# A change to a kernel

A Trainium2 kernel in raw Bass. Each change is traced through the code before it is run; then its result is given, and at the end why.

## The inputs

From the reference program:

~~~python
kernel_name = 'mk_gnn_ffn_d4_gnn_r16_923d71'
~~~

The reference program's inputs, by name, type and shape:

~~~text
x: float32 [625, 512]
src: int32 [10000]
dst: int32 [10000]
edge_attr_128: float32 [10000, 128]
node_vec1: float32 [625, 1]
L0_gnn_eps: float32 []
L0_gnn_W1: float32 [512, 1024]
L0_gnn_b1: float32 [1024]
L0_gnn_g1: float32 [1024]
L0_gnn_be1: float32 [1024]
L0_gnn_W2: float32 [1024, 512]
L0_gnn_b2: float32 [512]
L0_gnn_g2: float32 [512]
L0_gnn_be2: float32 [512]
L0_ffn_router_w: float32 [512, 8]
L0_ffn_w1: float32 [8, 512, 128]
L0_ffn_b1: float32 [8, 128]
L0_ffn_w2: float32 [8, 128, 512]
L0_ffn_b2: float32 [8, 512]
L0_ffn_gamma: float32 [8, 512]
L0_ffn_beta: float32 [8, 512]
L1_gnn_We: float32 [3, 128, 512]
L1_gnn_be: float32 [3, 512]
L1_gnn_eps: float32 [3]
L1_gnn_W1: float32 [3, 512, 512]
L1_gnn_b1: float32 [3, 512]
L1_gnn_W2: float32 [3, 512, 512]
L1_gnn_b2: float32 [3, 512]
L1_gnn_gamma: float32 [3, 512]
L1_gnn_beta: float32 [3, 512]
L1_gnn_Wf: float32 [512, 512]
L1_gnn_bf: float32 [512]
L1_ffn_w_gating: float32 [512, 6]
L1_ffn_gamma: float32 [512]
L1_ffn_w1: float32 [6, 512, 128]
L1_ffn_w2: float32 [6, 128, 512]
L2_gnn_f_w1: float32 [64, 16]
L2_gnn_f_b1: float32 [16]
L2_gnn_f_w2: float32 [16, 16]
L2_gnn_f_b2: float32 [16]
L2_gnn_s1_w: float32 [4, 16, 512]
L2_gnn_s1_b: float32 [4, 512]
L2_gnn_b1_w: float32 [4, 16, 512]
L2_gnn_b1_b: float32 [4, 512]
L2_gnn_wq: float32 [4, 512, 512]
L2_gnn_bq: float32 [4, 512]
L2_gnn_wk: float32 [4, 512, 512]
L2_gnn_bk: float32 [4, 512]
L2_gnn_wv: float32 [4, 512, 512]
L2_gnn_bv: float32 [4, 512]
L2_gnn_wo: float32 [4, 512, 512]
L2_gnn_bo: float32 [4, 512]
L2_gnn_s2_w: float32 [4, 16, 512]
L2_gnn_s2_b: float32 [4, 512]
L2_gnn_b2_w: float32 [4, 16, 512]
L2_gnn_b2_b: float32 [4, 512]
L2_gnn_m_w1: float32 [4, 512, 512]
L2_gnn_m_b1: float32 [4, 512]
L2_gnn_m_w2: float32 [4, 512, 512]
L2_gnn_m_b2: float32 [4, 512]
L2_ffn_router_w: float32 [64, 512]
L2_ffn_bias_corr: float32 [64]
L2_ffn_Wg: float32 [64, 512, 160]
L2_ffn_Wu: float32 [64, 512, 160]
L2_ffn_Wd: float32 [64, 160, 512]
L2_ffn_sWg: float32 [512, 512]
L2_ffn_sWu: float32 [512, 512]
L2_ffn_sWd: float32 [512, 512]
L3_gnn_W1: float32 [512, 512]
L3_gnn_b1: float32 [512]
L3_gnn_W2: float32 [512, 512]
L3_gnn_b2: float32 [512]
L3_ffn_gate_w: float32 [512, 8]
L3_ffn_gate_b: float32 [8]
L3_ffn_w1: float32 [8, 512, 1024]
L3_ffn_b1: float32 [8, 1024]
L3_ffn_w2: float32 [8, 1024, 512]
L3_ffn_b2: float32 [8, 512]
~~~

## The kernel

This version passes the check below. Parts that the changes do not touch are left out, as marked.

~~~python
import concourse.bass as bass
from concourse import mybir
from contextlib import ExitStack
F32 = mybir.dt.float32
BF16 = mybir.dt.bfloat16
I32 = mybir.dt.int32
U32 = mybir.dt.uint32
ALU = mybir.AluOpType
ACT = mybir.ActivationFunctionType
AX = mybir.AxisListType
N, E, D = 625, 10000, 512
R = 125
T = N // R
EC = E // R
HF = 313
NP = 2 * HF
KD = D // 128
NSLOT = 84
# ... lines 19 to 24 left out
    def mark(self, ins):
        ins.then_inc(self.sem, 1)
        self.n += 1
    def wait(self):
        self.engine.wait_ge(self.sem, self.n)
    def link(self, ins):
        self.mark(ins)
        self.wait()
class Ring:
    def __init__(self, readers, sems, slots):
        self.readers, self.sems, self.slots = readers, sems, slots
    def slot(self, j):
        return j % self.slots
# ... lines 38 to 45 left out
def halves(columns):
    return columns.rearrange("p (a n) -> p a n", a=2)
def matmul_rows(nc, out, lhs, rhs, nk):
    for k in range(nk):
        last = nc.tensor.matmul(out, lhs(k), rhs(k), start=(k == 0), stop=(k == nk - 1))
    return last
# ... lines 52 to 65 left out
def layer_norm_dve(nc, dve, b, chain, s, src, dst, eps_col=0, pre=None):
# ... lines 67 to 75 left out
    for t in range(T):
        nc.vector.tensor_scalar(dst[:, t, :], src[:, t, :], b.mv[0:R, t, 0:1], b.rstd[0:R, t:t + 1],
                                ALU.subtract, ALU.mult).then_inc(s["xn_ready"], 1)
def layer_norm_act(nc, act, b, s, eps):
    act.wait_ge(s["stats_ready"], 1)
    nc.scalar.activation(b.std[0:R, 0:T], b.var[0:R, 0:T], ACT.Sqrt, bias=eps).then_inc(s["std_ready"], 1)
def transposes_pe(nc, pe, b, s, src, ready, banks=(6, 7), identity=None):
    for t in range(T):
        if ready is not None:
            pe.wait_ge(ready, t + 1)
        if t >= 2:
            pe.wait_ge(s["xt_ready"], t - 1)
        for k in range(KD):
            last = nc.tensor.transpose(b.ps[:, banks[t % 2], k * R:(k + 1) * R],
                                       src[:, t, k * 128:(k + 1) * 128], b.ident[0:R, 0:R])
        last.then_inc(s["transposed"], 1)
def transposes_act(nc, act, b, s, dst, banks=(6, 7)):
    for t in range(T):
        act.wait_ge(s["transposed"], t + 1)
        nc.scalar.activation(dst[:, :, t * R:(t + 1) * R],
                             b.ps[:, banks[t % 2], 0:KD * R].rearrange("p (k n) -> p k n", k=KD),
                             ACT.Copy).then_inc(s["xt_ready"], 1)
# ... lines 98 to 125 left out
def gather_attributes(nc, pool, p, b, A, slots):
    for t in slots:
        if t >= GATHER_RING:
            pool.wait_ge(p.attr_in[t % GATHER_RING], 16 * (t // GATHER_RING))
        nc.gpsimd.indirect_dma_start(raw_slot(b, t), None, A["edge_attr_128"],
                                     bass.IndirectOffsetOnAxis(ap=b.slot_edge[:, t:t + 1], axis=0))\
            .then_inc(p.attr_in[t % GATHER_RING], 16)
def edges_block(nc, p, b, A):
# ... lines 134 to 138 left out
    p.g0_weights, p.f0_rows, p.f0_w1, p.f0_w2, p.f0_gamma = p.sems("g0_weights", "f0_rows", "f0_w1_in", "f0_w2_in",
                                                                  "f0_gamma_in")
    G, NG, NB = 10, EC // 10, T
    KR, RG, RR, LG = 6, 4, 3, 4
    groups = NSLOT // RG
    qt = b.QT[:, :, :].rearrange("p k n -> p (k n)")
    hf = b.H[:, :, :].rearrange("p t d -> p (t d)")
    def chunk(g):
        at = 8192 + 3968 * (g % 2)
        return (b.W[0:R, at:at + 128 * G].rearrange("p (j n) -> p j n", j=G),
                b.W[0:R, at + 128 * G:at + (128 + NSLOT) * G].rearrange("p (j n) -> p j n", j=G),
                b.W[0:R, at + 2128:at + 2128 + 2 * NSLOT * G].rearrange("p (j f n) -> p j f n", j=G, f=2))
    key_hot = [hf[:, 320 * u:320 * (u + 1)].bitcast(BF16) for u in range(KR)]
    zeros = hf[0:1, 1920:2176].bitcast(BF16)
# ... lines 153 to 162 stand in the diff
            sp.dma_start(b.idx_int[0:R, 0, :], A["src"]).then_inc(s["idx_in"], 16)
            sp.dma_start(b.idx_int[0:R, 1, :], A["dst"]).then_inc(s["idx_in"], 16)
            sp.dma_start(b.X[0:R, :, :], A["x"].rearrange("p (t d) -> p t d", t=T)).then_inc(s["x_in"], 16)
            sp.dma_start(b.cols[:, :], A["cols"]).then_inc(s["cols_in"], 16)
# ... lines 167 to 170 left out
            sp.dma_start(b.router[:, 0:32], A["L0_ffn_router_w"]).then_inc(p.f0_rows, 16)
            sp.dma_start(b.RB[0:8, 0:512], A["L0_ffn_beta"]).then_inc(p.f0_rows, 16)
            for i in range(3):
                sp.dma_start(b.RB[32 * i:32 * i + 8, 512:1024], A["L0_ffn_b2"]).then_inc(p.f0_rows, 16)
            sp.wait_ge(s["cols_in"], 32)
        @block.gpsimd
        def _(pool):
# ... lines 178 to 184 left out
            nc.gpsimd.memset(b.eps5[:, :], 1e-5).then_inc(s["pool_done"], 1)
            nc.gpsimd.memset(b.ident[:, :], 0.0).then_inc(s["ones_set"], 1)
            pool.wait_ge(s["ones_set"], 2)
            nc.gpsimd.affine_select(out=b.ident[:, :], in_=b.ident[:, :], compare_op=ALU.not_equal, fill=1.0,
                                    base=0, pattern=[[-1, 128]], channel_multiplier=1).then_inc(s["pool_done"], 1)
            nc.gpsimd.memset(b.RB[0:96, 512:1024], 0.0).then_inc(s["row_zero"], 1)
            nc.gpsimd.memset(zeros, 0.0).then_inc(s["zeros_ready"], 1)
            nc.gpsimd.memset(b.XT[:, :, :], 0.0).then_inc(s["pool_done"], 1)
            nc.gpsimd.memset(b.CNT[:, :, N:NP], 0.0).then_inc(s["pool_done"], 1)
# ... lines 194 to 200 stand in the diff
            pe.wait_ge(s["tiles_hot"], 1)
            pe.wait_ge(s["constants"], 2)
            hot = b.tile_hot[0:R, :, :].rearrange("p k j -> p (k j)")
            nc.tensor.matmul(b.ps[0:R, 0, 0:NB * EC], b.tri[0:R, 0:R], hot, start=True, stop=True)
            nc.tensor.matmul(b.ps[0:R, 1, 0:NB * EC], b.ones[0:R, 0:R], hot, start=True, stop=True)\
                .then_inc(s["summed"], 1)
            for g in range(NG):
                place_hot, _, fields = chunk(g)
                pe.wait_ge(s["hot_ready"], g + 1)
                for j in range(G):
                    last = nc.tensor.matmul(b.ps[:, 2, 0:2 * NSLOT], place_hot[:, j, :],
                                            fields[:, j, :, :].rearrange("p f n -> p (f n)"),
                                            start=(g == 0 and j == 0), stop=(g == NG - 1 and j == G - 1))
# ... lines 214 to 236 stand in the diff
        @block.vector
        def _(dve):
            c = Chain(dve, s["chain"])
# ... lines 240 to 305 left out
            for g in range(NG):
# ... lines 307 to 313 left out
                c.link(v.tensor_tensor(place_hot, b.iota[0:R, 0:128].unsqueeze(1).to_broadcast([R, G, 128]),
                                       q_of[:, j0:j1].unsqueeze(2).to_broadcast([R, G, 128]), ALU.is_equal))
                c.mark(v.tensor_tensor(fields[:, :, 0, :], slot_hot, key[:, j0:j1].unsqueeze(2).to_broadcast(wide),
                                       ALU.mult))
                v.tensor_tensor(fields[:, :, 1, :], slot_hot, b.eid[0:R, j0:j1].unsqueeze(2).to_broadcast(wide),
                                ALU.mult).then_inc(s["hot_ready"], 1)
            c.link(v.memset(b.slot_tile[0:R, :], 0.0))
            for k in range(NB):
                c.link(v.scalar_tensor_tensor(b.slot_tile[0:R, :], b.iota[0:R, 0:NSLOT], b.few[0:R, 3, k:k + 1],
# ... lines 323 to 333 stand in the diff
                c.mark(v.bn_stats(b.stats[0:R, t, :], b.X[0:R, t, :]))
            c.wait()
            for t in range(T):
# ... lines 337 to 340 left out
            f0, f1, f2 = (b.slot_float[:, i, :] for i in range(3))
            dve.wait_ge(s["sorted_mm"], NG)
            c.mark(v.tensor_copy(i0, b.ps[:, 2, 0:NSLOT]))
            v.tensor_copy(b.slot_edge[:, :], b.ps[:, 2, NSLOT:2 * NSLOT]).then_inc(s["edge_ready"], 1)
# ... lines 345 to 360 left out
            for t in range(NSLOT):
                if t >= KR:
                    dve.wait_ge(s["count_mm"], t - KR + 1)
                v.tensor_scalar(key_hot[t % KR], b.iota[:, :], b.slot_key[:, t:t + 1], None, ALU.is_equal)\
                    .then_inc(s["key_hot"], 1)
# ... lines 366 to 368 left out
                if 2 <= t < 2 + T:
                    k = t - 2
                    v.tensor_scalar(b.XN[0:R, k, :], b.X[0:R, k, :], b.mv[0:R, k, 0:1], b.rstd[0:R, k:k + 1],
# ... lines 372 to 379 stand in the diff
            act.wait_ge(s["stats_ready"], 1)
            nc.scalar.activation(b.std[0:R, 0:T], b.var[0:R, 0:T], ACT.Sqrt, bias=b.eps5[0:R, :])\
                .then_inc(s["std_ready"], 1)
            def distances(g):
                if g >= 2:
                    act.wait_ge(s["row_hot"], g - 1)
                for a in range(RG):
                    nc.scalar.activation(near[g % 2][:, a, :], b.iota[:, 0:R], ACT.Abs,
                                         bias=b.slot_near[:, RG * g + a:RG * g + a + 1]).then_inc(s["near"], 1)
            act.wait_ge(s["unpacked"], 1)
            distances(0)
            for g in range(groups):
                if g + 1 < groups:
                    distances(g + 1)
                act.wait_ge(s["near"], RG * (g + 1))
                if g >= RR:
                    act.wait_ge(s["count_mm"], RG * (g - RR + 1))
                nc.scalar.activation(row_hot[g % RR], near[g % 2], ACT.Relu, scale=-1.0, bias=1.0)\
# ... lines 398 to 407 stand in the diff
    groups = [list(range(G * g, G * (g + 1))) for g in range(NSLOT // G)]
    with nc.Block(no_gpsimd_drain=True) as block:
        def wait_stored(engine, g):
            engine.wait_ge(s["stored_dve" if g % 2 else "stored_act"], g // 2 + 1)
        @block.tensor
        def _(pe):
            for u in range(GATHER_RING):
                pe.wait_ge(p.attr_in[u], 16 * len(range(u, NSLOT, GATHER_RING)))
# ... lines 416 to 433 left out
def l0_gnn_block(nc, p, b, A):
# ... lines 435 to 437 left out
    H1, H2 = 2 * D // 128, D // 128
    W1 = b.W[:, 0:4096].rearrange("p (k n) -> p k n", k=KD)
    W2 = b.W[:, 4096:8192].rearrange("p (k n) -> p k n", k=H1)
    C = b.col_of
    with nc.Block(no_gpsimd_drain=True) as block:
        @block.sync
        def _(sp):
            gamma = b.KT[:, :, :].rearrange("p k n -> p (k n)")[:, 0:2048]
            sp.dma_start(gamma, A["L0_ffn_gamma"][2048:4096].partition_broadcast(128)).then_inc(p.f0_gamma, 16)
            sp.wait_ge(s["mm"], H2 + H1)
            sp.dma_start(b.W[:, 0:4096], A["L0_ffn_w1"]).then_inc(p.f0_w1, 16)
            sp.wait_ge(s["mm"], H2 + H1 + H2)
# ... lines 450 to 459 stand in the diff
            v = nc.vector
            c.mark(v.tensor_scalar(b.eps_col[0:R, :], b.eps_col[0:R, :], 1.0, None, ALU.add))
            for t in range(T):
                c.link(v.tensor_copy(b.P[0:R, t, :], b.CNT[0:R, t, :]))
                v.scalar_tensor_tensor(b.P[0:R, t, t * R:(t + 1) * R], b.ident[0:R, 0:R], b.eps_col[0:R, 0:1],
                                       b.CNT[0:R, t, t * R:(t + 1) * R], ALU.mult, ALU.add).then_inc(s["cnt_ready"], 1)
            def batch_norm(buf, nm, g, be, done_jobs, n):
                for m in range(nm):
                    dve.wait_ge(s["act"], done_jobs + m + 1)
                    c.mark(v.bn_stats(b.bn_st[:, m, 0, :], buf[:, m, 0:HF]))
                    c.link(v.bn_stats(b.bn_st[:, m, 1, :], buf[:, m, HF:N]))
                    c.link(v.bn_aggr(b.bn_mv[:, m, :], b.bn_st[:, m, :, :].rearrange("p a c -> p (a c)")))
                v.tensor_copy(b.bn_var[:, 0:nm], b.bn_mv[:, 0:nm, 1]).then_inc(s["bn_var"], 1)
                dve.wait_ge(s["bn_std"], n)
                c.link(v.reciprocal(b.bn_scale[:, 0:nm], b.bn_std[:, 0:nm]))
                c.link(v.tensor_tensor(b.bn_scale[:, 0:nm], b.bn_scale[:, 0:nm], b.cols[:, g:g + nm], ALU.mult))
# ... lines 476 to 481 stand in the diff
                dve.wait_ge(s["out_t"], t + 1)
                dve.wait_ge(s["sum_ready"], t + 1)
                v.tensor_tensor(b.X[0:R, t, :], b.H[0:R, t, :], b.ps[0:R, t % 4, :], ALU.add).then_inc(s["dve"], 1)
        @block.tensor
        def _(pe):
            for m in range(H2):
# ... lines 488 to 494 left out
                last.then_inc(s["mm"], 1)
            pe.wait_ge(p.g0_weights, 32)
            for m in range(H1):
                ring.acquire(pe, H2 + m)
                if m == 0:
                    ring.wait_read(pe, H2 - 1)
                matmul_columns(nc, b.slot(ring.slot(H2 + m)), 128, lambda k: W1[:, k, m * 128:(m + 1) * 128],
                               lambda k: b.XT[:, k, :], KD).then_inc(s["mm"], 1)
            for m in range(H2):
# ... lines 504 to 511 left out
                last.then_inc(s["mm"], 1)
            for t in range(T):
                if t >= 4:
                    pe.wait_ge(s["dve"], t - 3)
                for k in range(KD):
                    if t == 0:
                        pe.wait_ge(s["bn_done"], H1 + k + 1)
# ... lines 519 to 522 left out
        def _(act):
            for m in range(H2):
                act.wait_ge(s["mm"], m + 1)
                nc.scalar.activation(halves(b.XT[:, m, :]), b.slot(ring.slot(m))[:, :, 0:HF], ACT.Copy)\
                    .then_inc(s["act"], 1)
            for m in range(H1 + H2):
                j = H2 + m
                act.wait_ge(s["mm"], j + 1)
                buf, mm, col = (b.HT, m, C["b1"] + m) if m < H1 else (b.QT, m - H1, C["b2"] + m - H1)
                if m == H1:
                    act.wait_ge(s["mm"], j + 1)
                nc.scalar.activation(halves(buf[:, mm, :]), b.slot(ring.slot(j))[:, :, 0:HF], ACT.Identity,
                                     bias=b.cols[:, col:col + 1]).then_inc(s["act"], 1)
                if m == H1 - 1 or m == H1 + H2 - 1:
# ... lines 537 to 542 left out
                    for q in range(nm):
                        nc.scalar.activation(buf[:, q, :], buf[:, q, :], ACT.Relu, scale=b.bn_scale[:, q:q + 1],
                                             bias=b.bn_bias[:, q:q + 1]).then_inc(s["bn_done"], 1)
def experts_top2(nc, dve, act_unused, c, b, logits, out, s, count):
# ... lines 547 to 567 left out
    c.link(v.reduce_sum(b.few[0:R, 1, 0:T], b.gate_tmp[0:R, :, 0:8], AX.X))
    c.link(v.reciprocal(b.few[0:R, 2, 0:T], b.few[0:R, 1, 0:T]))
    v.tensor_tensor(out, b.gate_tmp[0:R, :, 0:8], b.few[0:R, 2, 0:T].unsqueeze(2).to_broadcast([R, T, 8]),
                    ALU.mult).then_inc(s["gates_ready"], 1)
def experts_top2_act(nc, act, b, s):
    act.wait_ge(s["logits_shifted"], 1)
    nc.scalar.activation(b.gate_tmp[0:R, :, 0:8], b.gate_tmp[0:R, :, 0:8], ACT.Exp).then_inc(s["gates_exp"], 1)
# ... lines 575 to 589 stand in the diff
        @block.sync
        def _(sp):
            sp.dma_start(half[0], A["L0_ffn_gamma"][0:2048].partition_broadcast(128)).then_inc(p.f0_gamma, 16)
        @block.vector
        def _(dve):
# ... lines 595 to 625 stand in the diff
                    if e:
                        if t == 0:
                            dve.wait_ge(s["affine"], e)
                    dve.wait_ge(s["y_read"], j + 1)
# ... lines 630 to 634 left out
                v.tensor_copy(b.var[0:R, 0:T], b.mv2[0:R, e % 2, :, 1]).then_inc(s["var_ready"], 1)
            def affine(e):
                dve.wait_ge(s["std_e"], e + 1)
                sc, bi = b.aff[0:R, e % 2, 0, :], b.aff[0:R, e % 2, 1, :]
                if e >= 2:
                    dve.wait_ge(s["normed"], T * (e - 1))
                c.link(v.reciprocal(sc, b.std[0:R, 0:T]))
                c.link(v.tensor_tensor(sc, sc, b.gates[0:R, :, e], ALU.mult))
# ... lines 643 to 654 stand in the diff
            for e in range(NE):
# ... lines 656 to 701 stand in the diff
                    j = e * T + t
# ... lines 703 to 727 stand in the diff
                    act.wait_ge(s["affine"], e)
# ... lines 729 to 742 stand in the diff
        @block.vector
        def _(dve):
            layer_norm_dve(nc, dve, b, Chain(dve, s0["chain"]), s0, b.X[0:R, :, :], b.H[0:R, :, :])
        @block.scalar
        def _(act):
            layer_norm_act(nc, act, b, s0, b.eps5[0:R, :])
# ... lines 749 to 752 left out
    sm = semaphores(p, "g1m", "chain", "agg_act", "agg_dve", "transposed", "xt_ready", "mm", "act", "dve", "relu",
# ... lines 754 to 767 left out
    with nc.Fori(0, 3) as layer:
        with nc.Block() as block:
            @block.sync
            def _(sp):
# ... lines 772 to 779 left out
                for t in range(T):
                    sp.wait_ge(se["hb_ready"], t + 1)
                    sp.dma_start(hb[t * R:(t + 1) * R, :], b.V[0:R, t, :]).then_inc(se["hb_stored"], 16)
# ... lines 783 to 788 left out
            def _(pool):
                pool.wait_ge(se["hb_stored"], 16 * T)
                for t in range(NSLOT):
                    if t >= GR:
                        pool.wait_ge(se["sum_mm"], t - GR + 1)
                    nc.gpsimd.indirect_dma_start(
                        edges[t % GR], None, hb,
                        bass.IndirectOffsetOnAxis(ap=b.slot_src[:, t:t + 1], axis=0)).then_inc(arrived[t % GR], 16)
            @block.tensor
            def _(pe):
# ... lines 799 to 807 left out
                for k in range(T):
                    nc.tensor.matmul(sums[:, k * D:(k + 1) * D], eps_eye, b.H[0:R, k, :], start=True, stop=False,
                                     skip_group_check=True)
                for t in range(NSLOT):
                    off = pe.value_load(b.slot_off[0:1, t:t + 1], min_val=0, max_val=(T - 1) * D)
# ... lines 813 to 816 left out
                    nc.tensor.matmul(sums[:, bass.ds(off, D)], hot[t % HR], edges[t % GR], start=False, stop=False,
                                     skip_group_check=True).then_inc(se["sum_mm"], 1)
                for k in range(T):
                    nc.tensor.matmul(sums[:, k * D:(k + 1) * D], zeros[:, 0:R], zeros[:, 0:D], start=False, stop=True,
                                     skip_group_check=True)
# ... lines 822 to 849 left out
        with nc.Block(no_gpsimd_drain=True) as block:
# ... lines 851 to 875 left out
            def _(act):
# ... lines 877 to 880 left out
                for m in range(KD):
                    act.wait_ge(s["mm"], m + 1)
                    nc.scalar.activation(halves(b.HT[:, m, :]), b.slot(ring.slot(m))[:, :, 0:HF], ACT.Relu,
                                         bias=b.lcols[:, m:m + 1]).then_inc(s["act"], 1)
# ... lines 885 to 936 left out
    NE = 6
# ... lines 938 to 1015 left out
                v.tensor_tensor(b.H[0:R, t, :], b.H[0:R, t, :], b.RB[0:R, 0:512], ALU.mult).then_inc(s["scaled"], 1)
# ... lines 1017 to 1051 left out
def l2_start_block(nc, p, b, A):
# ... lines 1053 to 1057 left out
    C = b.col_of
# ... lines 1059 to 1061 left out
    with nc.Block(no_gpsimd_drain=True) as block:
# ... lines 1063 to 1104 left out
        def _(act):
# ... lines 1106 to 1113 left out
            nc.scalar.activation(halves(hid), b.slot(0)[0:16, :, 0:HF], ACT.Silu,
                                 bias=b.cols[0:16, C["f_b1"]:C["f_b1"] + 1]).then_inc(s["h1"], 1)
            act.wait_ge(s["cond_mm"], 1)
            act.wait_ge(s["ones"], 1)
            nc.scalar.activation(halves(b.GT[0:16, :]), b.slot(1)[0:16, :, 0:HF], ACT.Identity,
                                 bias=b.cols[0:16, C["f_b2"]:C["f_b2"] + 1]).then_inc(s["cond"], 1)
# ... lines 1120 to 1138 left out
def l2_gnn_blocks(nc, p, b, A):
# ... lines 1140 to 1152 left out
    with nc.Fori(0, 4) as layer:
# ... lines 1154 to 1157 left out
        with nc.Block(no_gpsimd_drain=True) as block:
# ... lines 1159 to 1202 left out
            def _(act):
# ... lines 1204 to 1206 left out
                for m in range(NH):
                    j = NH + m
                    act.wait_ge(s["mm"], j + 1)
                    nc.scalar.activation(halves(b.KT[:, m, :]), b.slot(ring.slot(j))[:, :, 0:HF], ACT.Identity,
                                         bias=b.lcols[:, 4 + m:5 + m]).then_inc(s["act"], 1)
# ... lines 1212 to 1285 left out
                    v.tensor_tensor(b.H[0:R, t, :], b.H[0:R, t, :], b.XN[0:R, t, :], ALU.add).then_inc(s["added"], 1)
# ... lines 1287 to 1312 left out
        with nc.Block(no_gpsimd_drain=True) as block:
# ... lines 1314 to 1328 left out
                    v.tensor_tensor(b.H[0:R, t, :], b.H[0:R, t, :], b.V[0:R, t, :], ALU.add).then_inc(s["added"], 1)
# ... lines 1330 to 1343 left out
            def _(act):
                layer_norm_act(nc, act, b, s, b.eps5[0:R, :])
                transposes_act(nc, act, b, s, b.XT)
                for m in range(KD):
                    act.wait_ge(s["mm"], m + 1)
                    nc.scalar.activation(halves(b.HT[:, m, :]), b.slot(ring2.slot(m))[:, :, 0:HF], ACT.Relu,
                                         bias=b.lcols[:, 8 + m:9 + m]).then_inc(s["act"], 1)
# ... lines 1351 to 1358 left out
    NE, NG, TG, K = 64, 8, 4, 6
# ... lines 1360 to 1463 left out
                v.tensor_tensor(b.X[0:R, t, :], b.X[0:R, t, :], b.ps[0:R, t, :], ALU.add).then_inc(s["added"], 1)
# ... lines 1465 to 1467 left out
def route_block(nc, p, b, tag, r, hot, gates):
    NE, K, NS = r.ne, r.k, r.ns
# ... lines 1470 to 1482 left out
    before = scratch(0, (T + 1) * NE).rearrange("p (t e) -> p t e", t=T + 1)
    places = scratch(384, T * NE).rearrange("p (t e) -> p t e", t=T)
    pick = scratch(704, T * NE).rearrange("p (t e) -> p t e", t=T)
# ... lines 1486 to 1578 left out
def route_pool(nc, pool, b, s, r, U, arrived, scattered, transposed, scaled):
    NS = r.ns
# ... lines 1581 to 1637 left out
def l2_routed_blocks(nc, p, b, A, r):
    HE, HC = 160, 80
    NS, WR, GR, YR = r.ns, 7, 8, 4
# ... lines 1641 to 1824 left out
def l3_ffn_block(nc, p, b, A):
    NE = 8
    s = semaphores(p, "f3", "chain", "loaded", "stats_ready", "std_ready", "xn_ready", "transposed", "xt_ready", "logits",
             "logits_shifted", "gates_exp", "gates_ready", "gates_t", "gt_ready", "b2_mm", "b2_added")
    with nc.Block(no_gpsimd_drain=True) as block:
# ... lines 1830 to 1853 left out
        def _(act):
# ... lines 1855 to 1858 left out
            gt = b.GT[0:8, 0:4 * R].rearrange("p (t n) -> p t n", t=4)
# ... lines 1860 to 1875 left out
def l3_routed_blocks(nc, p, b, A, r):
    NS, U, H2 = r.ns, 2, 2 * D // 128
# ... lines 1878 to 1885 left out
    bias = [b.lcols[:, 0:8], b.lcols[:, 8:16]]
# ... lines 1887 to 1889 left out
    with nc.Block() as block:
# ... lines 1891 to 1945 left out
        def _(act):
            def step(sl, i, u):
                act.wait_ge(w1_in[u], 32 * (i + 1))
                for m in range(H2):
                    act.wait_ge(s["hidden_mm"], sl * H2 + m + 1)
                    if m == 0:
                        wait_positive(act, s["y_mm"], sl - 1)
                    nc.scalar.activation(hT[u][:, m, :], b.ps[:, 1 + m % 4, 0:128], ACT.Relu,
                                         bias=bias[u][:, m:m + 1]).then_inc(s["hidden_ready"], 1)
            steps(act, step)
        @block.vector
        def _(dve):
            v = nc.vector
            def rows_out(sl, u):
                dve.wait_ge(s["x_mm"], sl + 1)
                if not (isinstance(sl, int) and sl < 2):
                    dve.wait_ge(s["hidden_mm"], (sl - 1) * H2)
                v.tensor_scalar(xT[u % 2], b.ps[:, 0, :].rearrange("p (k n) -> p k n", k=KD), 1.0, None, ALU.mult)\
                    .then_inc(s["xt_ready"], 1)
            def step(sl, i, u):
                if inside(sl + 1):
                    rows_out(sl + 1, u + 1)
                dve.wait_ge(s["y_mm"], sl + 1)
                wait_positive(dve, scattered[u], 16 * i)
                v.tensor_scalar(b.result[u][:, :], b.ps[:, 6 + u, :], b.slot_weight[:, bass.ds(sl, 1)], None,
                                ALU.mult).then_inc(s["scaled"], 1)
            rows_out(0, 0)
            steps(dve, step)
def output_block(nc, p, b, out):
    stored, = p.sems("out_stored")
    with nc.Block() as block:
        @block.sync
        def _(sp):
            sp.dma_start(out.rearrange("p (t d) -> p t d", t=T), b.X[0:R, :, :]).then_inc(stored, 16)
# ... lines 1980 to 1982 left out
def build(nc, A, out, hb, route2, route3):
    ctx = ExitStack()
    with ctx:
# ... lines 1986 to 1988 left out
        b.ps = ctx.enter_context(nc.psum_tensor("ps", [128, 8, 512], F32))
        b.slot = lambda j: b.ps[:, 2 * j:2 * j + 2, :]
        b.X = sb("X", [128, T, D])
        b.XN = sb("XN", [128, T, D])
        b.H = sb("H", [128, T, D])
        b.V = sb("V", [128, T, D])
        b.XT = sb("XT", [128, KD, NP])
        b.HT = sb("HT", [128, 8, NP])
        b.QT = sb("QT", [128, KD, NP])
        b.KT = sb("KT", [128, KD, NP])
        b.CNT = sb("CNT", [128, T, NP])
# ... lines 2000 to 2002 left out
        b.RB = sb("RB", [128, 2048])
        b.ident, b.tri = sb("ident", [128, 128]), sb("tri", [128, 128])
# ... lines 2005 to 2009 left out
        b.cols = sb("cols", [128, sum(n for _, n in _COLS)])
        b.col_of, at = {}, 0
# ... lines 2012 to 2015 left out
        b.eps5, b.eps6, b.half_pi = sb("eps5", [128, 1]), sb("eps6", [128, 1]), sb("half_pi", [128, 1])
# ... lines 2017 to 2023 left out
        b.router = b.RB[:, 1536:1792]
        b.logits, b.gates = sb("logits", [128, T, 8]), sb("gates", [128, T, 8])
        b.gate_tmp, b.gate_hot = sb("gate_tmp", [128, T, 8]), sb("gate_hot", [128, T, 8])
        b.top_val, b.top_idx, b.top_idxf = (sb("top_val", [128, T, 8]), sb("top_idx", [128, T, 8], U32),
# ... lines 2028 to 2033 stand in the diff
        b.smax, b.nmax, b.den = sb("smax", [128, 20]), sb("nmax", [128, 20]), sb("den", [128, 20])
        b.scatter_idx = [sb(f"scatter_idx{u}", [128, 1], I32) for u in range(SLOT_UNROLL)]
        b.gather_idx = [sb(f"gather_idx{u}", [128, 1], I32) for u in range(SLOT_UNROLL)]
        qt, kt = (x[:, :, :].rearrange("p k n -> p (k n)") for x in (b.QT, b.KT))
# ... lines 2038 to 2043 left out
        b.slot_src, b.slot_edge, b.slot_off = (lf[:, 512 + 128 * i:512 + 128 * i + NSLOT].bitcast(I32) for i in range(3))
# ... lines 2045 to 2053 left out
        b.affine = [ht[0:17, 0:2 * D], ht[0:17, 3200:3200 + 2 * D]]
        at = [0]
        def take(n):
            at[0] += n
            return ht[:, at[0] - n:at[0]]
        b.tile_ge, b.tile_hot = (take(T * EC).rearrange("p (k j) -> p k j", k=T) for _ in range(2))
        b.scan_a, b.scan_b = (take(T * (EC + 64)).rearrange("p (k j) -> p k j", k=T) for _ in range(2))
        b.slot_tmp = take(6 * EC).rearrange("p (a j) -> p a j", a=6)
        b.place = take(3 * EC).bitcast(I32).rearrange("p (a j) -> p a j", a=3)
# ... lines 2063 to 2069 stand in the diff
        release_semaphores(nc, p)
        attributes_block(nc, p, b, A)
        l1_gnn_blocks(nc, p, b, A, hb)
        release_semaphores(nc, p)
# ... lines 2074 to 2090 left out
def _layout(inputs):
# ... lines 2092 to 2104 left out
    cols = [col(a["L0_gnn_b1"]), col(a["L0_gnn_g1"]), col(a["L0_gnn_be1"]), col(a["L0_gnn_b2"]), col(a["L0_gnn_g2"]),
# ... lines 2106 to 2155 left out
    A = {k[3:]: nc.dram_tensor(k, v.shape, mybir.dt.from_np(v.dtype), kind="ExternalInput").ap()
         for k, v in arrays.items()}
# ... lines 2158 to 2169 left out
~~~

## The check

Each version is built for the chip and then run in the instruction-level simulator with its race detector on. The run must end, and the outputs must be finite and agree with the reference within bounds. A version can fail by a data race, a semaphore race, a deadlock, NaN or inf, wrong values, a read of memory that it has not written, or a refusal by the build. The simulator fills memory that was never written with NaN and refuses most reads of bytes that still belong to an earlier tile.

## Change 1, to the kernel above

~~~diff
--- before.py
+++ after.py
@@ -153,10 +153,12 @@
     near = [qt[:, 512 * u:512 * u + RG * R].rearrange("p (a n) -> p a n", a=RG) for u in range(2)]
     row_hot = [qt[:, 1024 + 256 * u:1280 + 256 * u].bitcast(BF16)[:, 0:RG * R].rearrange("p (a n) -> p a n", a=RG)
                for u in range(RR)]
-    counts = b.ps[0:R, :, :].rearrange("p a n -> p (a n)")[:, 0:3328]
+    counts = b.ps[0:R, :, :].rearrange("p a n -> p (a n)")
+    near_tiles, far_tiles = counts[:, 0:1280], counts[:, 1536:4096]
     def counts_of(k):
-        at = 640 * k + (128 if k >= 3 else 0)
-        return counts[:, at:at + 640].rearrange("p (a n) -> p a n", a=T)[:, :, 0:R]
+        of = near_tiles.rearrange("p (d a n) -> p d a n", d=T, a=2)[:, :, k, 0:R] if k < 2 else \
+            far_tiles.rearrange("p (d a n) -> p d a n", d=T, a=4)[:, :, k - 2, 0:R]
+        return b.CNT[0:R, k, 0:N].rearrange("p (d n) -> p d n", d=T), of
     with nc.Block(no_gpsimd_drain=True) as block:
         @block.sync
         def _(sp):
@@ -194,7 +196,9 @@
             nc.gpsimd.memset(b.eps6[:, :], 1e-6).then_inc(s["pool_done"], 1)
             nc.gpsimd.memset(b.half_pi[:, :], TWO_PI / 4).then_inc(s["pool_done"], 1)
             pool.wait_ge(s["edge_ready"], 1)
-            gather_attributes(nc, pool, p, b, A, range(0, EARLY))
+            for t in range(EARLY):
+                pool.wait_ge(s["count_mm"], 3 * t + 1)
+                gather_attributes(nc, pool, p, b, A, (t,))
             pool.wait_ge(s["pool_done"], 6)
         @block.tensor
         def _(pe):
@@ -214,23 +218,24 @@
                 last.then_inc(s["sorted_mm"], 1)
             pe.wait_ge(s["zeros_ready"], 1)
             pe.wait_ge(s["unpacked"], 1)
-            for a in range(7):
+            for a in range(8):
                 nc.tensor.matmul(b.ps[0:R, a, :], zeros[:, 0:R], zeros[:, 0:512], start=True, stop=False,
                                  skip_group_check=True)
             pe.wait_ge(s["offsets"], 1)
             bases = [[pe.alloc_register(f"count_base{i}_{u}") for u in range(LG)] for i in range(2)]
             for t in range(NSLOT):
                 if t % LG == 0:
-                    pe.load(bases[t // LG % 2], b.slot_count[0:1, t:t + LG])
-                off = pe.snap(bases[t // LG % 2][t % LG], min_val=0, max_val=(T - 1) * 640 + 128)
+                    pe.load(bases[t // LG % 2], b.slot_off[0:1, t:t + LG])
+                off = pe.snap(bases[t // LG % 2][t % LG], min_val=0, max_val=(T - 1) * D)
+                half = pe.snap(off >> 1, min_val=0, max_val=(T - 1) * D // 2)
                 pe.wait_ge(s["key_hot"], t + 1)
                 pe.wait_ge(s["row_hot"], t // RG + 1)
-                for k in range(T):
-                    last = nc.tensor.matmul(counts[:, 128 * k:][:, bass.ds(off, R)], row_hot[t // RG % RR][:, t % RG, :],
-                                            key_hot[t % KR][:, 128 * k:128 * k + R], start=False, stop=False,
-                                            skip_group_check=True)
-                last.then_inc(s["count_mm"], 1)
-            for a in range(7):
+                row = row_hot[t // RG % RR][:, t % RG, :]
+                nc.tensor.matmul(near_tiles[:, bass.ds(half, 256)], row, key_hot[t % KR][:, 0:256], start=False,
+                                 stop=False, skip_group_check=True)
+                nc.tensor.matmul(far_tiles[:, bass.ds(off, 384)], row, key_hot[t % KR][:, 256:640], start=False,
+                                 stop=False, skip_group_check=True).then_inc(s["count_mm"], 1)
+            for a in range(8):
                 last = nc.tensor.matmul(b.ps[0:R, a, :], zeros[:, 0:R], zeros[:, 0:512], start=False, stop=True,
                                         skip_group_check=True)
             last.then_inc(s["counted"], 1)
@@ -323,11 +328,7 @@
                                               b.slot_tile[0:R, :], ALU.is_ge, ALU.add))
             c.link(v.tensor_scalar(b.slot_tile[0:R, :], b.slot_tile[0:R, :], float(NB - 1), float(D),
                                    ALU.min, ALU.mult))
-            c.mark(v.tensor_copy(b.slot_off[0:R, :], b.slot_tile[0:R, :]))
-            third = b.slot_float[0:R, 0, :]
-            c.link(v.tensor_scalar(third, b.slot_tile[0:R, :], 3.0 * D, 128.0, ALU.is_ge, ALU.mult))
-            v.scalar_tensor_tensor(b.slot_count[0:R, :], b.slot_tile[0:R, :], 640.0 / D, third, ALU.mult, ALU.add)\
-                .then_inc(s["offsets"], 1)
+            v.tensor_copy(b.slot_off[0:R, :], b.slot_tile[0:R, :]).then_inc(s["offsets"], 1)
             for t in range(T):
                 if t == 0:
                     dve.wait_ge(s["x_in"], 16)
@@ -372,8 +373,8 @@
                                     ALU.subtract, ALU.mult).then_inc(s["xn_ready"], 1)
             dve.wait_ge(s["pool_done"], 6)
             dve.wait_ge(s["counted"], 1)
-            for k in (3, 4):
-                v.tensor_copy(b.CNT[0:R, :, k * R:(k + 1) * R], counts_of(k)).then_inc(s["cnt_dve"], 1)
+            for k in (2, 3, 4):
+                v.tensor_copy(*counts_of(k)).then_inc(s["cnt_dve"], 1)
         @block.scalar
         def _(act):
             act.wait_ge(s["pool_done"], 1)
@@ -398,10 +399,9 @@
                     .then_inc(s["row_hot"], 1)
             act.wait_ge(s["pool_done"], 6)
             act.wait_ge(s["counted"], 1)
-            for k in (0, 1, 2):
-                nc.scalar.activation(b.CNT[0:R, :, k * R:(k + 1) * R], counts_of(k), ACT.Copy)\
-                    .then_inc(s["cnt_act"], 1)
-EARLY = 40
+            for k in (0, 1):
+                nc.scalar.activation(*counts_of(k), ACT.Copy).then_inc(s["cnt_act"], 1)
+EARLY, LATE = 28, 16
 def attributes_block(nc, p, b, A):
     s = semaphores(p, "attr", "transposed", "stored_act", "stored_dve")
     G = 4
@@ -450,10 +450,16 @@
             sp.dma_start(b.W[:, 4096:8192], A["L0_ffn_w2"]).then_inc(p.f0_w2, 16)
         @block.gpsimd
         def _(pool):
-            for t in range(T):
-                nc.gpsimd.tensor_tensor(b.H[0:R, t, :], b.X[0:R, t, :], b.XN[0:R, t, :], ALU.add)\
-                    .then_inc(s["sum_ready"], 1)
-            gather_attributes(nc, pool, p, b, A, range(EARLY, NSLOT))
+            slot = EARLY
+            for m in range(H2 + H1 + H2):
+                pool.wait_ge(s["mm"], m + 1)
+                if m == H2:
+                    for t in range(T):
+                        nc.gpsimd.tensor_tensor(b.H[0:R, t, :], b.X[0:R, t, :], b.XN[0:R, t, :], ALU.add)\
+                            .then_inc(s["sum_ready"], 1)
+                n = 2 if m < H2 + H1 else 4
+                gather_attributes(nc, pool, p, b, A, range(slot, slot + n))
+                slot += n
         @block.vector
         def _(dve):
             c = Chain(dve, s["chain"])
@@ -476,6 +482,18 @@
                 c.link(v.tensor_tensor(b.bn_bias[:, 0:nm], b.bn_scale[:, 0:nm], b.bn_mv[:, 0:nm, 0], ALU.mult))
                 v.tensor_tensor(b.bn_bias[:, 0:nm], b.cols[:, be:be + nm], b.bn_bias[:, 0:nm], ALU.subtract)\
                     .then_inc(s["bn_affine"], 1)
+            b2 = b.RB[0:96, 512:1024]
+            rest, rounded = b.V[0:96, 0, :], b.V[0:96, 1, 0:256].bitcast(BF16)
+            dve.wait_ge(p.f0_rows, 80)
+            c.mark(v.tensor_tensor(b.pick_f32[0:96, :], b.ident[0:96, 0:8], b.ident[0:96, 32:40], ALU.add))
+            c.link(v.tensor_copy(rounded, b2))
+            c.link(v.tensor_tensor(rest, b2, rounded, ALU.subtract))
+            c.mark(v.tensor_tensor(b.pick[0:96, :], b.pick_f32[0:96, :], b.ident[0:96, 64:72], ALU.add))
+            c.mark(v.tensor_copy(b.pieces[0:32, :], rounded[0:32, :]))
+            c.mark(v.tensor_copy(b.pieces[32:64, :], rest[32:64, :]))
+            c.link(v.tensor_copy(rounded[64:96, :], rest[64:96, :]))
+            c.link(v.tensor_tensor(rest[64:96, :], rest[64:96, :], rounded[64:96, :], ALU.subtract))
+            c.mark(v.tensor_copy(b.pieces[64:96, :], rest[64:96, :]))
             batch_norm(b.HT, H1, C["g1"], C["be1"], H2, 1)
             batch_norm(b.QT, H2, C["g2"], C["be2"], H2 + H1, 2)
             for t in range(T):
@@ -575,15 +593,14 @@
 def l0_ffn_block(nc, p, b, A):
     s = semaphores(p, "f0", "chain", "stats_ready", "std_ready", "xn_ready", "transposed", "xt_ready",
              "logits", "logits_copied", "logits_shifted", "gates_exp", "gates_ready", "gates_t", "gt_ready", "beta_mm", "beta_added",
-             "hidden_mm", "hidden_ready", "y_mm", "y_read", "var_ready", "std_e", "affine", "normed", "scaled", "added")
-    NE = 8
+             "hidden_mm", "hidden_ready", "y_mm", "y_read", "var_ready", "std_e", "affine", "normed", "scaled", "added",
+             "added_pool")
+    NE, TD = 8, 3
+    TP = T - TD
     W1 = b.W[:, 0:4096].rearrange("p (e k f) -> p e k f", e=NE, k=KD)
     W2 = b.W[:, 4096:8192].rearrange("p (e n) -> p e n", e=NE)
     half = [x[:, :, :].rearrange("p k n -> p (k n)")[:, 0:2048] for x in (b.QT, b.KT)]
     gamma = [h[:, 512 * e:512 * (e + 1)] for h in half for e in range(4)]
-    b2 = b.RB[0:96, 512:1024]
-    pieces = b.QT[:, :, :].rearrange("p k n -> p (k n)")[0:96, 2048:2304].bitcast(BF16)
-    rest, rounded = b.HT[0:96, 7, 0:512], b.HT[0:96, 6, 0:256].bitcast(BF16)
     S = [b.H[0:R, :, :], b.V[0:R, :, :], b.P[0:R, :, 0:D]]
     C = b.col_of["f0b1"]
     with nc.Block(no_gpsimd_drain=True) as block:
@@ -595,31 +612,23 @@
             c = Chain(dve, s["chain"])
             v = nc.vector
             layer_norm_dve(nc, dve, b, c, s, b.X[0:R, :, :], b.XN[0:R, :, :])
-            dve.wait_ge(p.f0_rows, 80)
-            c.mark(v.tensor_tensor(b.pick_f32[0:96, :], b.ident[0:96, 0:8], b.ident[0:96, 32:40], ALU.add))
-            c.link(v.tensor_copy(rounded, b2))
-            c.link(v.tensor_tensor(rest, b2, rounded, ALU.subtract))
-            c.mark(v.tensor_tensor(b.pick[0:96, :], b.pick_f32[0:96, :], b.ident[0:96, 64:72], ALU.add))
-            c.mark(v.tensor_copy(pieces[0:32, :], rounded[0:32, :]))
-            c.mark(v.tensor_copy(pieces[32:64, :], rest[32:64, :]))
-            c.link(v.tensor_copy(rounded[64:96, :], rest[64:96, :]))
-            c.link(v.tensor_tensor(rest[64:96, :], rest[64:96, :], rounded[64:96, :], ALU.subtract))
-            c.link(v.tensor_copy(pieces[64:96, :], rest[64:96, :]))
             dve.wait_ge(s["logits"], 1)
             v.tensor_copy(b.logits[0:R, :, 0:8], b.ps[0:R, 5, 0:40].rearrange("p (t e) -> p t e", t=T))\
                 .then_inc(s["logits_copied"], 1)
             dve.wait_ge(s["logits_copied"], 1)
             experts_top2(nc, dve, None, c, b, b.logits[0:R, :, 0:8], b.gates[0:R, :, 0:8], s, 0)
-            for t in range(T):
-                dve.wait_ge(s["beta_mm"], t + 1)
-                v.tensor_tensor(b.X[0:R, t, :], b.X[0:R, t, :], b.ps[0:R, 4 + t % 2, :], ALU.add)\
-                    .then_inc(s["beta_added"], 1)
+            dve.wait_ge(s["gates_ready"], 1)
+            def wait_added(e, t):
+                if t < TD:
+                    dve.wait_ge(s["added"], TD * e + t + 1)
+                else:
+                    dve.wait_ge(s["added_pool"], TP * e + t - TD + 1)
             def statistics(e):
                 sb = S[e % 3]
                 for t in range(T):
                     j = e * T + t
                     if e >= 3:
-                        dve.wait_ge(s["added"], T * (e - 3) + t + 1)
+                        wait_added(e - 3, t)
                     dve.wait_ge(s["y_mm"], j + 1)
                     v.tensor_tensor(sb[:, t, :], b.XN[0:R, t, :], b.ps[0:R, 4 + j % 4, :], ALU.add)\
                         .then_inc(s["y_read"], 1)
@@ -643,12 +652,12 @@
                 v.scalar_tensor_tensor(bi, b.mv2[0:R, e % 2, :, 0], -1.0, sc, ALU.mult, ALU.mult)\
                     .then_inc(s["affine"], 1)
             def accumulate(e):
-                for t in range(T):
+                for t in range(TD):
                     dve.wait_ge(s["scaled"], e * T + t + 1)
-                    if e or t >= 0:
-                        dve.wait_ge(s["beta_added"], T)
                     if e:
-                        dve.wait_ge(s["added"], T * (e - 1) + t + 1)
+                        dve.wait_ge(s["added"], TD * (e - 1) + t + 1)
+                    if e == NE - 1:
+                        dve.wait_ge(s["beta_added"], t + 1)
                     v.tensor_tensor(b.X[0:R, t, :], b.X[0:R, t, :], S[e % 3][:, t, :], ALU.add)\
                         .then_inc(s["added"], 1)
             statistics(0)
@@ -656,46 +665,51 @@
                 affine(e)
                 if e + 1 < NE:
                     statistics(e + 1)
+                else:
+                    for t in range(T):
+                        dve.wait_ge(s["beta_mm"], t + 1)
+                        wait_added(e - 1, t)
+                        v.tensor_tensor(b.X[0:R, t, :], b.X[0:R, t, :], b.ps[0:R, 2 + t % 2, :], ALU.add)\
+                            .then_inc(s["beta_added"], 1)
                 accumulate(e)
         @block.gpsimd
         def _(pool):
             pool.wait_ge(p.f0_gamma, 32)
+            slot = NSLOT - LATE
             for e in range(NE):
                 for t in range(T):
                     pool.wait_ge(s["normed"], e * T + t + 1)
                     nc.gpsimd.tensor_tensor(S[e % 3][:, t, :], S[e % 3][:, t, :], gamma[e][0:R, :], ALU.mult)\
                         .then_inc(s["scaled"], 1)
+                for t in range(TD, T):
+                    pool.wait_ge(s["scaled"], e * T + t + 1)
+                    if e:
+                        pool.wait_ge(s["added_pool"], TP * (e - 1) + t - TD + 1)
+                    if e == NE - 1:
+                        pool.wait_ge(s["beta_added"], t + 1)
+                    nc.gpsimd.tensor_tensor(b.X[0:R, t, :], b.X[0:R, t, :], S[e % 3][:, t, :], ALU.add)\
+                        .then_inc(s["added_pool"], 1)
+                gather_attributes(nc, pool, p, b, A, range(slot, slot + LATE // NE))
+                slot += LATE // NE
         @block.tensor
         def _(pe):
-            transposes_pe(nc, pe, b, s, b.XN[0:R, :, :], s["xn_ready"])
-            pe.wait_ge(s["xt_ready"], T)
-            pe.wait_ge(p.f0_rows, 80)
-            for t in range(T):
-                last = matmul_rows(nc, b.ps[0:R, 5, t * 8:(t + 1) * 8], lambda k: b.XT[:, k, t * R:(t + 1) * R],
-                                   lambda k: b.router[:, k * 8:(k + 1) * 8], KD)
-            last.then_inc(s["logits"], 1)
             def hidden(e):
                 if e >= 2:
                     pe.wait_ge(s["hidden_ready"], e - 1)
                 matmul_columns(nc, b.slot(e % 2), 128, lambda k: W1[:, e, k, :], lambda k: b.XT[:, k, :], KD)\
                     .then_inc(s["hidden_mm"], 1)
+            transposes_pe(nc, pe, b, s, b.XN[0:R, :, :], s["xn_ready"])
+            pe.wait_ge(s["xt_ready"], T)
             pe.wait_ge(p.f0_w1, 16)
             hidden(0)
+            pe.wait_ge(p.f0_rows, 80)
+            for t in range(T):
+                last = matmul_rows(nc, b.ps[0:R, 5, t * 8:(t + 1) * 8], lambda k: b.XT[:, k, t * R:(t + 1) * R],
+                                   lambda k: b.router[:, k * 8:(k + 1) * 8], KD)
+            last.then_inc(s["logits"], 1)
             hidden(1)
-            pe.wait_ge(s["gates_ready"], 1)
-            for t in range(T):
-                last = nc.tensor.transpose(b.ps[0:8, 6 + t // 4, (t % 4) * 128:(t % 4) * 128 + R],
-                                           b.gates[0:R, t, 0:8], b.ident[0:R, 0:R])
-            last.then_inc(s["gates_t"], 1)
-            pe.wait_ge(s["gt_ready"], 2)
+            pe.wait_ge(p.f0_w2, 16)
             pe.wait_ge(s["logits_copied"], 1)
-            for t in range(T):
-                if t >= 2:
-                    pe.wait_ge(s["beta_added"], t - 1)
-                nc.tensor.matmul(b.ps[0:R, 4 + t % 2, :], b.GT[0:8, t * R:(t + 1) * R], b.RB[0:8, 0:512],
-                                 start=True, stop=True).then_inc(s["beta_mm"], 1)
-            pe.wait_ge(s["beta_added"], T)
-            pe.wait_ge(p.f0_w2, 16)
             for e in range(NE):
                 pe.wait_ge(s["hidden_ready"], e + 1)
                 for t in range(T):
@@ -703,25 +717,34 @@
                     if j >= 4:
                         pe.wait_ge(s["y_read"], j - 3)
                     bank = b.ps[0:R, 4 + j % 4, :]
-                    nc.tensor.matmul(bank, b.pick[0:96, e:e + 1].to_broadcast([96, R]), pieces, start=True, stop=False)
+                    nc.tensor.matmul(bank, b.pick[0:96, e:e + 1].to_broadcast([96, R]), b.pieces, start=True, stop=False)
                     nc.tensor.matmul(bank, b.HT[:, e, t * R:(t + 1) * R], W2[:, e, :], start=False, stop=True)\
                         .then_inc(s["y_mm"], 1)
                 if e + 2 < NE:
                     hidden(e + 2)
+                if e == NE - 2:
+                    pe.wait_ge(s["gates_ready"], 1)
+                    for t in range(T):
+                        last = nc.tensor.transpose(b.ps[0:8, t // 4, (t % 4) * 128:(t % 4) * 128 + R],
+                                                   b.gates[0:R, t, 0:8], b.ident[0:R, 0:R])
+                    last.then_inc(s["gates_t"], 1)
+            pe.wait_ge(s["gt_ready"], 2)
+            for t in range(T):
+                if t >= 2:
+                    pe.wait_ge(s["beta_added"], t - 1)
+                nc.tensor.matmul(b.ps[0:R, 2 + t % 2, :], b.GT[0:8, t * R:(t + 1) * R], b.RB[0:8, 0:512],
+                                 start=True, stop=True).then_inc(s["beta_mm"], 1)
         @block.scalar
         def _(act):
-            layer_norm_act(nc, act, b, s, b.eps5[0:R, :])
-            transposes_act(nc, act, b, s, b.XT)
-            for e in range(2):
+            def hidden_out(e):
                 act.wait_ge(s["hidden_mm"], e + 1)
                 nc.scalar.activation(halves(b.HT[:, e, :]), b.slot(e % 2)[:, :, 0:HF], ACT.Relu,
                                      bias=b.cols[:, C + e:C + e + 1]).then_inc(s["hidden_ready"], 1)
+            layer_norm_act(nc, act, b, s, b.eps5[0:R, :])
+            transposes_act(nc, act, b, s, b.XT)
+            hidden_out(0)
             experts_top2_act(nc, act, b, s)
-            act.wait_ge(s["gates_t"], 1)
-            gt = b.GT[0:8, 0:4 * R].rearrange("p (t n) -> p t n", t=4)
-            nc.scalar.activation(gt, b.ps[0:8, 6, :].rearrange("p (t n) -> p t n", t=4)[:, :, 0:R], ACT.Copy)\
-                .then_inc(s["gt_ready"], 1)
-            nc.scalar.activation(b.GT[0:8, 4 * R:N], b.ps[0:8, 7, 0:R], ACT.Copy).then_inc(s["gt_ready"], 1)
+            hidden_out(1)
             for e in range(NE):
                 act.wait_ge(s["var_ready"], e + 1)
                 if e:
@@ -729,14 +752,18 @@
                 nc.scalar.activation(b.std[0:R, 0:T], b.var[0:R, 0:T], ACT.Sqrt, bias=b.eps6[0:R, :])\
                     .then_inc(s["std_e"], 1)
                 if e + 2 < NE:
-                    act.wait_ge(s["hidden_mm"], e + 3)
-                    nc.scalar.activation(halves(b.HT[:, e + 2, :]), b.slot(e % 2)[:, :, 0:HF], ACT.Relu,
-                                         bias=b.cols[:, C + e + 2:C + e + 3]).then_inc(s["hidden_ready"], 1)
+                    hidden_out(e + 2)
                 act.wait_ge(s["affine"], e + 1)
                 for t in range(T):
                     nc.scalar.activation(S[e % 3][:, t, :], S[e % 3][:, t, :], ACT.Identity,
                                          scale=b.aff[0:R, e % 2, 0, t:t + 1], bias=b.aff[0:R, e % 2, 1, t:t + 1])\
                         .then_inc(s["normed"], 1)
+                if e == NE - 2:
+                    act.wait_ge(s["gates_t"], 1)
+                    gt = b.GT[0:8, 0:4 * R].rearrange("p (t n) -> p t n", t=4)
+                    nc.scalar.activation(gt, b.ps[0:8, 0, :].rearrange("p (t n) -> p t n", t=4)[:, :, 0:R], ACT.Copy)\
+                        .then_inc(s["gt_ready"], 1)
+                    nc.scalar.activation(b.GT[0:8, 4 * R:N], b.ps[0:8, 1, 0:R], ACT.Copy).then_inc(s["gt_ready"], 1)
 def l1_gnn_blocks(nc, p, b, A, hb):
     s0 = semaphores(p, "g1s", "chain", "stats_ready", "std_ready", "xn_ready")
     with nc.Block(no_gpsimd_drain=True) as block:
@@ -2028,6 +2055,7 @@
                                             sb("top_idxf", [128, T, 8]))
         b.combine = b.RB[:, 512:832].rearrange("p (t e) -> p t e", t=T)
         b.GT = sb("GT", [128, NP])
+        b.pieces = b.RB[0:96, 1792:2048].bitcast(BF16)
         b.pick_f32, b.pick = sb("pick_f32", [128, 8]), sb("pick", [128, 8], BF16)
         b.few, b.few_int = sb("few", [128, 5, T]), sb("few_int", [128, 2, T], I32)
         b.row_has = sb("row_has", [128, T])
@@ -2063,7 +2091,7 @@
         b.slot_tile = take(NSLOT)
         b.slot_int = take(4 * NSLOT).bitcast(I32).rearrange("p (a j) -> p a j", a=4)
         b.slot_float = take(3 * NSLOT).rearrange("p (a j) -> p a j", a=3)
-        b.slot_near, b.slot_key, b.slot_count = take(NSLOT), take(NSLOT), take(NSLOT).bitcast(I32)
+        b.slot_near, b.slot_key = take(NSLOT), take(NSLOT)
         edges_block(nc, p, b, A)
         l0_gnn_block(nc, p, b, A)
         l0_ffn_block(nc, p, b, A)
~~~

### Trace

1. Hunks, in order.
 - Edges: `counts` becomes all 8 banks, split into `near_tiles` (columns 0:1280) and `far_tiles` (1536:4096), and `counts_of` returns a destination and a source.
 - Pool in edges: 28 early gathers, each behind `count_mm`.
 - PE in edges: 8 zeroing matmuls, two matmuls per slot, offsets from `slot_off` plus `half`.
 - DVE in edges: `slot_count` goes, and `offsets` moves to the `slot_off` copy. Evacuation is split 3 on DVE and 2 on ACT.
 - GNN: pool paced by `mm`, with the H sum moved to m == 4. The b2 split moves here, with scratch in V and `pieces` in RB 1792:2048.
 - FFN: `added_pool`, TD = 3, beta moved to the end, banks 0/1 for gate transposes and 2/3 for beta, late gathers, PE and ACT reordered.
 - Build: `b.pieces` added, `slot_count` removed.

2. Count layout. `slot_off` holds 512·tile, so `half` = 256·tile. Near writes land at 0, 256, 512, 768 and 1024, 256 wide; none crosses a 512-column bank. Far writes start at 1536 + 512·tile, 384 wide, so tile 4 uses 3584:3968 in bank 7. The maximum slices are 1024+256 = 1280 and 2048+384 ≤ 2560.
 Is the transposed `counts_of` the same mapping? The old code put offset tile k, key tile a at `CNT[p, a, kR+n]`. The new code puts key tile k, offset tile d at `CNT[p, k, dR+n]`. Key columns 0:256 hold key tiles 0 and 1, and 256:640 hold tiles 2 to 4 (`k - 2`). The mapping is the same.

3. Zeroing. `for a in range(8)` sets bits in all banks before any `start=False`. The Trainium skill says a matmul without `first_mm` adds where the bit is set. The zero operands put 0 in the columns, so the sums start from zero. Banks 0 to 2 were read earlier by DVE; the `unpacked` wait that guarded them still stands. Bank 7 has no other printed user in this block.

4. Registers. `pe.load(bases[...], b.slot_off[0:1, t:t + LG])` follows `pe.wait_ge(s["offsets"], 1)`, and the copy into `slot_off` carries that increment. It reads `slot_tile` after a `c.link`. 84 is a multiple of 4, so the last load takes 80:84. `half` is taken after each `off`, before its base set is reloaded 8 slots later. Whether a second snap per trip exhausts registers is not shown. The expression itself is an ordinary value operation, so a small risk stays.

5. `count_mm` rises once per slot, on the far matmul. Can `key_hot` be rewritten while the near one reads it? The near matmul is earlier on PE, and the skill has matmuls complete in program order. Closed.

6. Evacuation banks: DVE reads 1536:4096, banks 3 to 7, and ACT reads 0:1280, banks 0 to 2. They share no bank. Both wait for `counted`, on the last closing matmul. No printed line waits on `cnt_dve` or `cnt_act`.

7. Early gathers: t = 0, 13, 27 wait for `count_mm` 1, 40 and 82, all at most 84. PE needs nothing from the pool after `zeros_ready`, and all six `pool_done` increments precede these waits. There is no cycle.

8. GNN gathers: H2 = 4, H1 = 8. Trips 0 to 11 take 2 each (28 to 52) and trips 12 to 15 take 4 each (52 to 68). `NSLOT - LATE` = 68, so FFN continues there: 8 × 2 reaches 84. Each slot appears once and in order, so the `attr_in` counts match the attributes wait `16 * len(range(u, NSLOT, GATHER_RING))`.
 Does `slot_edge` survive until FFN? It is `lf[:, 640:724]`, between `slot_src` and `slot_off`, and both of those are read in L1 after FFN. No printed FFN line writes under those names; the definition of `lf` is left out. `raw_slot` is also left out, but the old version's raw slots had to survive FFN already; only the new `pieces` and V writes add conflicts, and V is written in FFN in both versions.

9. The H sum at m == 4 needs `mm` 5. PE's fifth job depends on the weights, ACT and the ring, not on `sum_ready`. DVE reads `sum_ready` only after both batch norms. No deadlock. H held `key_hot` in the closed edges block.

10. The b2 split. `f0_rows` reaches 80 from five DMAs: router, beta, and three b2. `rounded` and `rest` are linked before their readers; `pieces` rows 0:32, 32:64 and 64:96 are all written. The two inputs of each `tensor_tensor` start in equal quadrants within b2/V. The `pick` add reads `ident[0:96, 0:8]`-like slices, all starting at partition 0.
 The last copy is only marked, but `batch_norm` links follow and the block ends before FFN's PE reads `b.pieces`. RB 1792:2048 is past `router` (1536:1792); RB 512:1024 is unchanged. V in GNN has no printed other user, and it cannot hold `lf`, since L1 writes V while `slot_src` is still needed.

11. FFN start. Transposes use banks 6/7, and `xt_ready` ≥ 5 precedes hidden(0) in banks 0/1, logits in bank 5, and hidden(1) in banks 2/3. ACT runs `hidden_out(0)`, then the Exp that waits for `logits_shifted`, then `hidden_out(1)`. Does PE wait for something behind Exp before logits? hidden(0) and hidden(1) have no `hidden_ready` wait, so logits issue freely. Bank 5 is reused by y only after `logits_copied`. Closed.

12. Middle trip, e = 3. DVE `statistics(4)` waits for the adds of expert 1: `added` ≥ 3+t+1 for t < 3, `added_pool` ≥ 2+1 and 2+2 for t = 3, 4. Pool increments for expert 1 reach 4. Pool expert 1 depends on `normed` up to 10 and its own gathers, both already reachable. S[e%3] is thus free on all five tiles before rewriting.

13. X is now shared. Tiles 0 to 2 belong to DVE, 3 and 4 to the pool. Beta on DVE waits `wait_added(6, t)`: t = 3 needs `added_pool` 13, t = 4 needs 14, which is what pool experts 0 to 6 produce. The last pool adds wait for `beta_added` 4 and 5, and DVE's wait for 1 to 3. Pool reads its own multiply after `scaled`, which meets the skill's warning about consecutive Pool instructions. First writes of X at e = 0 follow the layer norm through `xn_ready`, y, affine and `normed`.

14. Gate transposes at e = 6 write banks 0/1. hidden(6) used that slot; PE waited `hidden_ready` ≥ 7 at the start of e = 6, so its read is over. ACT waits `gates_t` after expert 6's `normed`. PE gets there with y 30 to 34, whose `y_read` (up to 31) comes from `statistics(6)`, run in DVE trip 5. No ACT dependence closes a cycle. Beta uses banks 2/3 after `hidden_ready` 8, with alternation guarded by `beta_added` t-1. DVE's beta waits come after `statistics(7)`, so y of expert 7 is not blocked.

15. `gates_ready` is now waited by DVE before affine uses gates, replacing the order that the removed beta loop gave. `GT` is read after `gt_ready` 2. Bank 4 to 7 rotation is unchanged.

16. Weighing. No counted wait falls short, no bank is shared, and no buffer is read before its write on the printed lines. The riskiest new access is the split X accumulation with the late beta add, closed by `wait_added(e - 1, t)` and `pool.wait_ge(s["beta_added"], t + 1)`. The remaining doubt lies in the extra snap and unseen `raw_slot`/`lf`. The forecast is a pass.

Verdict before the run: it passes the check (chance of passing: 82 in 100).

### Result

The version failed with a semaphore race.

~~~text
SemaphoreRace: SP (I-4176) clears semaphore 177:f0_added_pool from 16 to 0 but is not ordered after these increments of it, which may then land after it:
  Pool (I-3707) (incremented it to 15)
  Pool (I-3711) (incremented it to 16)
~~~

## Trying a fix

The message says that SP clears `f0_added_pool` from 16 to 0 while Pool's increments to 15 and 16 are unordered before it. Change 1 gave Pool the adds for tiles 3 and 4: `TP` = 2 over `NE` = 8 experts makes 16 increments. The largest counted wait is 14, from `wait_added(e - 1, t)` in trip 7 (2·6 + 4 - 3 + 1) and from Pool's own wait at e = 7. The last two increments have no waiter. Old Pool work ended in `scaled`, which DVE waited for. The block is likely opened with `no_gpsimd_drain=True`, so its end supplies no completion. A repair can wait for 16 before Pool leaves the block. Doing it on Pool also completes its writes of `b.X` before the next block; its `scaled` increments are already waited for up to 40.

~~~diff
--- before.py
+++ after.py
@@ -692,4 +692,5 @@
                 gather_attributes(nc, pool, p, b, A, range(slot, slot + LATE // NE))
                 slot += LATE // NE
+            pool.wait_ge(s["added_pool"], TP * NE)
         @block.tensor
         def _(pe):
~~~

Pool now leaves the block only after count 16, so both named increments precede the clear through the block's end. The wait cannot deadlock: 16 is exactly the number of adds, and the last two need `beta_added` 4 and 5, which DVE supplies without waiting for the end of Pool. Other Pool increments have waiters on printed lines. What remains is a later fault that the run had not reached, such as a gather slot or a numerical bound. Chance of passing: 88 in 100.

The patched version passed the check.

The run confirms that waiting for 16 on Pool cures the race; the patched version was not run on a chip. That `b.X` would otherwise be read too early is not shown by a run. The bodies of `nc.Block` and `release_semaphores` are not printed; that the block's end puts what Pool has waited for before the clear is inferred from the pass. The forecast's "Other Pool increments have waiters on printed lines" is false for `row_zero`, whose waiter is not printed.

## Why change 1 failed

Deciding rule, from the message: a semaphore may be cleared only once every earlier increment of it is ordered before the clear. Before change 1, Pool's last FFN increments outside the gathers were on `scaled`, and DVE waited for all 40 in `accumulate`.

The same fault could show on hardware (not run): the Trainium skill's PSUM page says that a sequencer waits for dispatch, not completion, so late increments could land after the clear and leave the semaphore nonzero.

The trace in hindsight. Step 13 followed `added_pool` to 14 and said of the last Pool adds only what they wait for; it did not ask who waits for them. Step 16 then stated "No counted wait falls short", which covers missing increments, not increments without a waiter. It placed the remaining doubt in the extra snap and in `raw_slot` and `lf`, while the fault lay in the new semaphore. No step asked what the end of the FFN block leaves unfinished on Pool.

The printed code gave the means to ask: a new semaphore that Pool increments, the line `with nc.Block(no_gpsimd_drain=True) as block:` in `l0_ffn_block`, and `release_semaphores(nc, p)` before `attributes_block`. Comparing with the old `scaled` would have exposed the gap.

Step 13 also left open whether later readers of X tiles 3 and 4 are ordered after Pool's last adds; in the patched version the wait on Pool orders them. The numbers recounted in steps 7, 8 and 12 hold.

To carry over. When a change adds increments on Pool, or removes waits for them, in a block opened with `no_gpsimd_drain=True`, check that every increment is ordered before the next clear of its semaphore. For Pool's increments in such a block, a final count above the highest value that any engine waits for shows which increments may still need an order.
